# A change to a kernel

A Trainium2 kernel in Tile. Each change is traced through the code before it is run; then its result is given, and at the end why.

## The inputs

From the reference program:

~~~python
kernel_name = 'mk_gnn_preln_d2_gnn_r8_844b83'
~~~

The reference program's inputs, by name, type and shape:

~~~text
x: float32 [6250, 512]
src: int32 [100000]
dst: int32 [100000]
edge_attr_8: float32 [100000, 8]
L0_gnn_W: float32 [512, 512]
L0_gnn_b: float32 [512]
L0_gnn_w_att_src: float32 [8, 64]
L0_gnn_w_att_dst: float32 [8, 64]
L1_gnn_W_self: float32 [512, 512]
L1_gnn_W_neigh: float32 [512, 512]
L1_gnn_bias: float32 [512]
L1_gnn_gamma: float32 [512]
L1_gnn_beta: float32 [512]
~~~

## The kernel

This version passes the check below. Parts that the changes do not touch are left out, as marked.

~~~python
from contextlib import ExitStack
import concourse.bass as bass
import concourse.tile as tile
from concourse import mybir
from concourse.bass import ds
from concourse._compat import with_exitstack
FT = mybir.dt.float32
FR = mybir.dt.float32r
I32 = mybir.dt.int32
AF = mybir.ActivationFunctionType
OP = mybir.AluOpType
AX = mybir.AxisListType
N, D, E, H = 6250, 512, 100000, 8
NT = 50
NP = 51 * 128
SPARE = 50
NQ = 4
NL = 196
ES = NL * 128
T = 3
NW = 66
M = 64
PADE = E + 25440
PADROW = NP - 1
TS = 8
NS = NW + TS
RW = 520
AW = 521
XW = 516
CH = 10
BIG = 1.0e38
EPS = 1e-5
@with_exitstack
# ... lines 34 to 40 stand in the diff
    ed_d = dram("ed_d", [NT * 128, H])
    pen_d = dram("pen_d", [NQ, ES + 128])
    acc0_d = dram("acc0_d", [NP, AW])
    acc1_d = dram("acc1_d", [NP, D])
    x1_d = dram("x1_d", [NP, XW])
    h1_d = dram("h1_d", [NP, D])
    con = ctx.enter_context(tc.tile_pool(name="con", bufs=1))
    ps = ctx.enter_context(tc.tile_pool(name="ps", bufs=1, space=bass.MemoryType.PSUM))
    def bank(tag, bufs=1):
        return ps.tile([128, 512], FT, name="ps_" + tag, tag=tag, bufs=bufs)
    A.preload_act_table_set("natural_log_exp_and_others")
    jp = con.tile([128, 128], I32, name="jp")
    G.iota(jp, pattern=[[1, 128]], base=0, channel_multiplier=-1)
    ident = con.tile([128, 128], FT, name="ident")
    V.tensor_scalar(ident, jp, 0.0, None, op0=OP.is_equal)
    iota = con.tile([128, 256], FT, name="iota")
    G.iota(iota, pattern=[[1, 256]], base=0, channel_multiplier=0, allow_small_or_imprecise_dtypes=True)
    kj = con.tile([128, 128], FT, name="kj")
    V.tensor_scalar(kj, jp, -1.0, None, op0=OP.mult)
# ... lines 60 to 63 left out
    diag = con.tile([128, H + 1], FT, name="diag")
    V.tensor_reduce(diag[:, 0:H], ident.rearrange("p (q c) -> p c q", q=4)[:, 0:H, :], axis=AX.X, op=OP.add)
    V.tensor_copy(diag[:, H:H + 1], diag[:, 0:1])
    rhsf = []
    for i in range(2):
        t_ = con.tile([128, H + 1], FT, name=f"rhsf{i}")
        V.tensor_copy(t_, diag)
        rhsf.append(t_)
    exs = []
    for i in range(2):
        t_ = con.tile([128, 2, T, 2, H + 1], FT, name=f"ex{i}")
        V.memset(t_, 1.0)
        exs.append(t_)
    edb = []
    for i in range(3):
        t_ = con.tile([128, 2, 64], FT, name=f"edb{i}")
        G.memset(t_, 0.0)
        edb.append(t_)
    pcol = con.tile([128, 1], FT, name="pcol")
    V.tensor_scalar(pcol, jp[:, 0:1], -1.0, None, op0=OP.mult)
    zrow = con.tile([128, D + 16], FT, name="zrow")
    G.memset(zrow, 0.0)
    for r0, n in ((N, 128), (N + 128, 128), (N + 256, NP - N - 256)):
        A.dma_start(acc0_d[r0:r0 + n, :], zrow[:n, 0:AW])
        A.dma_start(acc1_d[r0:r0 + n, :], zrow[:n, 0:D])
    A.dma_start(pen_d[:, ES:ES + 128], zrow[0:NQ, 0:128])
    ones2 = con.tile([2, 128], FR, name="ones2")
    V.tensor_copy(ones2, ones[0:2, :])
    def split_rows(pool, src, name):
        b2 = pool.tile([2, D], FT, name=name + "_b2")
        A.dma_start(b2, bass.AP(tensor=src.tensor, offset=src.offset, ap=[[0, 2], [1, D]]))
        hi = pool.tile([2, D], FR, name=name + "_hi")
        V.tensor_copy(hi, b2)
        lo = pool.tile([2, D], FT, name=name + "_lo")
        V.tensor_tensor(out=lo, in0=b2, in1=hi.bitcast(FT), op=OP.subtract)
        V.tensor_scalar(b2, hi.bitcast(FT), ident[0:2, 0:1], None, op0=OP.mult)
        rows = con.tile([2, D], FR, name=name + "_rows")
        V.scalar_tensor_tensor(rows, lo, ident[0:2, 1:2], b2, op0=OP.mult, op1=OP.add)
        return rows
    def split_weight(pool, w, name):
        raw = pool.tile([128, 4, D], FT, name=name + "_raw", tag="wraw")
        A.dma_start(raw, w.rearrange("(k p) o -> p k o", p=128))
        hi = pool.tile([128, 4, D], FR, name=name + "_whi")
        lo = pool.tile([128, 4, D], FR, name=name + "_wlo")
        for k in range(4):
# ... lines 109 to 115 stand in the diff
        A.activation(y, v, AF.Ln)
        A.activation(y, y, AF.Exp, scale=-0.5)
        yield
        t_ = pool.tile([128, n], FT, name=name + "_t")
        V.tensor_tensor(out=t_, in0=y, in1=y, op=OP.mult)
        yield
        V.tensor_tensor(out=t_, in0=t_, in1=v, op=OP.mult)
# ... lines 123 to 131 stand in the diff
    rpos = con.tile([128, NW], FT, name="rpos")
    btab = con.tile([1, NQ, NW], I32, name="btab")
    tab = con.tile([1, 128], I32, name="tab")
    flag = con.tile([1, 1], I32, name="flag")
    ms = con.tile([128, 1], FT, name="ms")
    V.memset(ms, -BIG)
    V.memset(dsr[:, NW - 1], -1.0)
    V.memset(shp[:, :, 0:1], 0.0)
    st = {}
    pro = ExitStack()
    wp = pro.enter_context(tc.tile_pool(name="wp", bufs=1))
    dpool = pro.enter_context(tc.tile_pool(name="dpool", bufs=2))
    whi, wlo = split_weight(wp, wt0, "w0")
    brow0 = split_rows(wp, b0, "b0")
    watt = wp.tile([128, 2, D], FT, name="watt")
    for i, w in enumerate((wsrc, wdst)):
        A.dma_start(watt[:, i], bass.AP(tensor=w.tensor, offset=w.offset, ap=[[0, 128], [1, D]]))
    GN = 5
    NG = NT // GN
    xg, mvg, rsg, nbg = {}, {}, {}, {}
    def load_x(g):
        xg[g] = dpool.tile([128, GN, D], FT, name="xg", bufs=4)
        if g == 0:
            for i in range(GN):
                S.dma_start(xg[g][:, i], x[i * 128:(i + 1) * 128])
        else:
            S.dma_start(xg[g], x[g * GN * 128:(g + 1) * GN * 128].rearrange("(t p) d -> p t d", p=128))
# ... lines 159 to 161 left out
    ip = pro.enter_context(tc.tile_pool(name="ip", bufs=1))
    dn = ip.tile([125, 800], I32, name="dn")
    A.dma_start(dn, dstp[1:1 + E].rearrange("(p e) -> p e", p=125))
    dp = ip.tile([125, 800], I32, name="dp")
    A.dma_start(dp, dstp[0:E].rearrange("(p e) -> p e", p=125))
    bqi = ip.tile([128, 3], I32, name="bqi")
    A.dma_start(bqi, bass.AP(tensor=dstp.tensor, offset=dstp.offset + 1 + E // 4, ap=[[0, 128], [E // 4, 3]]),
                allow_slow_non_contiguous=True)
# ... lines 170 to 175 left out
    sint = ip.tile([1, 4], I32, name="sint")
    sreg = {}
    def i_convert():
        G.tensor_copy(dnf, dn)
        G.tensor_copy(dpf, dp)
# ... lines 181 to 185 left out
    def i_count():
        junk = ip.tile([125, 800], FT, name="junk")
        for q in range(1, NQ):
            V.tensor_scalar(junk, dnf, blo[0:125, q:q + 1], 0.0, op0=OP.is_lt, op1=OP.add,
                            accum_out=cnt[0:125, q:q + 1])
        V.scalar_tensor_tensor(junk, dpf, 0.0, dnf, op0=OP.add, op1=OP.is_gt, accum_out=cnt[0:125, 0:1])
    def i_starts():
        p = bank("s")
        P.matmul(p[:, 0:4], ones, cnt, start=True, stop=True)
        V.tensor_copy(csum, p[:, 0:4])
        V.tensor_copy(sint, csum[0:1, :])
    sn = ip.tile([98, NQ, 2, 128], I32, name="sn")
    dnn = ip.tile([98, NQ, 2, 128], I32, name="dnn")
    dpp = ip.tile([98, NQ, 2, 128], I32, name="dpp")
    def i_load():
        for q in range(NQ):
            sreg[q] = 0 if q == 0 else S.value_load(sint[0:1, q:q + 1], min_val=0, max_val=E)
            for t_, src, o in ((sn, srcp, 0), (dnn, dstp, 1), (dpp, dstp, 0)):
                S.dma_start(t_[:, q], src[ds(sreg[q] + o, ES)].rearrange("(f p e) -> p f e", p=98, e=128))
    snf = ip.tile([98, NQ, 2, 128], FT, name="snf")
    dnnf = ip.tile([98, NQ, 2, 128], FT, name="dnnf")
    dppf = ip.tile([98, NQ, 2, 128], FT, name="dppf")
    def i_float():
        G.tensor_copy(snf, sn)
        G.tensor_copy(dnnf, dnn)
        G.tensor_copy(dppf, dpp)
    dstt = ip.tile([128, NQ, NL], FT, name="dstt")
    def i_turn(srcs, dest, f):
        p = bank("z")
        pv = p[:, 0:392].rearrange("p (q t) -> p q t", q=4)
        for q in range(NQ):
            P.transpose(pv[:, q], srcs[:, q, f], ident[0:98, 0:98])
        A.activation(dest[:, :, f * 98:f * 98 + 98], pv, AF.Copy)
# ... lines 219 to 225 stand in the diff
    br = ip.tile([1, NQ, NW], FT, name="br")
    bmx = ip.tile([1, NQ], FT, name="bmx")
    bbs = ip.tile([128, NQ, NW], FT, name="bbs")
    dfb = ip.tile([128, NQ, NW], FT, name="dfb")
    def i_base():
        V.tensor_copy(dfr, dstt[0:1, :, 0:NL:T])
        V.tensor_scalar(bmx, bhi[0:1, :], -float(M), 0.0, op0=OP.add, op1=OP.max)
        V.tensor_tensor(out=br, in0=dfr, in1=bmx.unsqueeze(2).to_broadcast([1, NQ, NW]), op=OP.min)
        V.memset(br[:, 0, 0:1], 0.0)
        V.tensor_copy(btab, br)
    def i_spread():
        for row, dest in ((br, bbs), (dfr, dfb)):
            p = bank("z")
            pv = p[:, 0:NQ * NW]
            P.matmul(pv, ones[0:1, :], row.rearrange("p q w -> p (q w)"), start=True, stop=True)
            V.tensor_copy(dest.rearrange("p q w -> p (q w)"), pv)
    def i_rel():
        w = NW - 1
        for q in range(NQ):
            p_, q2 = divmod(q, 2)
            V.tensor_tensor(out=dsr[:, 0:w, p_, :, q2], in0=dstt[:, q, 0:w * T].rearrange("p (w j) -> p w j", j=T),
                            in1=bbs[:, q, 0:w].unsqueeze(2).to_broadcast([128, w, T]), op=OP.subtract)
            V.tensor_tensor(out=dsr[:, w, p_, 0:1, q2], in0=dstt[:, q, w * T:w * T + 1], in1=bbs[:, q, w:w + 1],
                            op=OP.subtract)
    def i_shift():
        for q in range(NQ):
            p_, q2 = divmod(q, 2)
            r = slice(64 * q2, 64 * q2 + 64)
            V.tensor_tensor(out=shp[r, p_, 1:NW], in0=bbs[r, q, 1:NW], in1=bbs[r, q, 0:NW - 1], op=OP.subtract)
        rf = ip.tile([128, NW], FT, name="rf")
        rm = ip.tile([128, NW], FT, name="rm")
        V.memset(rpos, 0.0)
        for q in range(NQ):
            r = slice(32 * q, 32 * q + 32)
            V.tensor_tensor(out=rf[r, 1:NW], in0=dfb[r, q, 1:NW], in1=bbs[r, q, 0:NW - 1], op=OP.subtract)
            V.tensor_scalar(rm[r, 1:NW], rf[r, 1:NW], float(M - 1), None, op0=OP.is_le)
            V.scalar_tensor_tensor(rpos[r, 1:NW], rf[r, 1:NW], float(M * q + 1), rm[r, 1:NW], op0=OP.add, op1=OP.mult)
        V.tensor_scalar(rpos, rpos, -1.0, None, op0=OP.add)
    R = 64
    sl = {}
    def i_slot1():
        r1 = ip.tile([R, 2], FT, name="r1")
        V.tensor_scalar(r1[:, 0:1], pcol[0:R], 128.0, None, op0=OP.mult)
        V.tensor_scalar(r1[:, 1:2], pcol[0:R], 128.0, 128.0, op0=OP.mult, op1=OP.add)
# ... lines 270 to 279 left out
        V.tensor_tensor(out=kc, in0=kc, in1=it, op=OP.mult)
# ... lines 281 to 285 left out
        V.tensor_tensor(out=rk[:, 1:2], in0=rk[:, 1:2], in1=late, op=OP.add)
# ... lines 287 to 289 left out
    def i_slot2():
# ... lines 291 to 298 left out
        rs = ip.tile([R, 2], FT, name="rs")
        V.tensor_copy(rs, p2[0:R, 0:2])
        u = ip.tile([R, 1], FT, name="u")
        V.tensor_tensor(out=u, in0=rs[:, 1:2], in1=pcol[0:R], op=OP.subtract)
        sl.update(rs=rs, u=u)
    def i_slot3():
# ... lines 305 to 310 left out
        V.tensor_tensor(out=tm, in0=tm, in1=iota[0:R, 0:R], op=OP.add)
        tcol = ip.tile([R, 1], FT, name="tcol")
        V.scalar_tensor_tensor(ur, tm, 1.0, ident[0:R, 0:R], op0=OP.mult, op1=OP.mult, accum_out=tcol)
        oh = ip.tile([R, 128], FT, name="oh_s")
        V.tensor_scalar(oh, iota[0:R, 0:128], tcol, None, op0=OP.is_equal)
        r50 = ip.tile([R, 1], FT, name="r50")
        V.tensor_scalar(r50, sl["rs"][:, 0:1], -float(SPARE), None, op0=OP.add)
# ... lines 318 to 329 left out
        V.tensor_tensor(out=wn, in0=wn, in1=b1.unsqueeze(2).to_broadcast([1, NQ, NW]), op=OP.min)
        V.tensor_tensor(out=wn, in0=wn, in1=br, op=OP.subtract)
# ... lines 332 to 334 left out
        V.tensor_tensor(out=d4, in0=bhi[0:1], in1=blo[0:1], op=OP.subtract)
# ... lines 336 to 341 left out
        V.tensor_tensor(out=d4, in0=s5[:, 1:5], in1=s5[:, 0:4], op=OP.subtract)
# ... lines 343 to 353 left out
            mvg[g] = dpool.tile([128, GN, 2], FT, name="mv")
# ... lines 355 to 357 left out
    def scales(g):
        mv = mvg.pop(g)
# ... lines 360 to 371 left out
    def turn(t):
        hn = st.pop(("hn", t))
        pt = bank("t")
# ... lines 375 to 382 left out
    def mult(t):
# ... lines 384 to 387 left out
        P.matmul(pm, ones2, brow0, start=False, stop=True)
# ... lines 389 to 393 left out
        G.tensor_tensor(out=pr, in0=hr[:, None, 0:D].to_broadcast([128, 2, D]), in1=watt, op=OP.mult)
        st["pr", t] = (pr, hr)
    def heads(t):
        pr, hr = st.pop(("pr", t))
        V.tensor_reduce(hr[:, D:RW + H], pr.rearrange("p a (h d) -> p (a h) d", d=64), axis=AX.X, op=OP.add)
        S.dma_start(h0_d[t * 128:(t + 1) * 128, :], hr[:, 0:RW])
        S.dma_start(ed_d[t * 128:(t + 1) * 128, :], hr[:, RW:RW + H])
    def run(gen):
        for _ in gen:
            pass
    steps.pop(0)()
    for g in range(2):
        for i in range(GN):
            stats(g, i)
        run(scales(g))
    work = []
    def fill(n):
        while work and n:
            try:
                next(work[0])
                n -= 1
            except StopIteration:
                work.pop(0)
    for t in range(-3, NT + 2):
        g, i = divmod(t, GN)
        if t >= 0 and i == 0 and g + 3 < NG:
            load_x(g + 3)
        if t + 3 < NT:
            norm(t + 3)
        if 0 <= t + 2 < NT:
            turn(t + 2)
        fill(1)
        if 2 <= t:
            heads(t - 2)
        fill(1)
        if 0 <= t < NT:
            if g + 2 < NG:
                stats(g + 2, i)
                if i == GN - 1:
                    work.append(scales(g + 2))
            mult(t)
        fill(1)
        if t % 2 == 1 and steps:
            steps.pop(0)()
    while steps:
        steps.pop(0)()
    dbg = getattr(tc, "dbg", None)
    if dbg:
# ... lines 442 to 451 stand in the diff
    def base(k, q):
# ... lines 453 to 458 stand in the diff
            for j in range(njof(k)):
                for q2 in range(2):
# ... lines 461 to 474 stand in the diff
            for h in range(4):
                P.transpose(pv[:, h], av[0:NQ * nt, h0 + h], ident[0:NQ * nt, 0:NQ * nt])
            A.activation(at[:, h0:h0 + 4, 0:NQ * nt], pv, AF.Copy)
    def load_edges(k):
        n = njof(k) * 128
        eb = edb[k % 3]
        for q in range(NQ):
            p, q2 = divmod(q, 2)
            S.dma_start(eb[64 * q2:64 * q2 + 64, p, 32 * q2:32 * q2 + H], ed_d[ds(base(k, q), M), :])
        PEN[k] = pn = lp.tile([128, T * 128 + 1], FT, name="pn", bufs=4)
        for q in range(NQ):
            S.dma_start(pn[32 * q:32 * q + 32, 0:n + 1],
                        bass.AP(tensor=pen_d.tensor, offset=pen_d.offset + q * (ES + 128) + k * T * 128,
# ... lines 488 to 494 stand in the diff
                            in1=dsr[:, k].rearrange("p a j b -> p (a j b)").unsqueeze(2).to_broadcast([128, 4 * T, M]),
                            op=OP.is_equal)
        else:
            for p in range(2):
                V.tensor_tensor(out=oh[:, p, 0], in0=iota[:, None, 0:M].to_broadcast([128, 2, M]),
                                in1=dsr[:, k, p, 0, :].unsqueeze(2).to_broadcast([128, 2, M]), op=OP.is_equal)
    def carry_sel(k):
# ... lines 502 to 545 stand in the diff
        nt = min(CH * T, NL - c * CH * T)
        at = AT[c][:, :, 0:NQ * nt].rearrange("p h (q t) -> p q t h", q=NQ)
        for p in range(2):
            A.activation(ex[:, p, 0:nj, :, 0:H],
# ... lines 550 to 613 stand in the diff
            p, q2 = divmod(q, 2)
            i_ = S.dma_start(acc[ds(base(k, q), M), :], WS[k][64 * q2:64 * q2 + 64, p, 0:width])
# ... lines 616 to 629 stand in the diff
        SA[s] = (r, sa, sx)
    def slot_run(s):
# ... lines 632 to 692 stand in the diff
    gb = wp1.tile([128, 2, D], FT, name="gb")
    for i, v in enumerate((gamma1, beta1)):
        A.dma_start(gb[:, i], bass.AP(tensor=v.tensor, offset=v.offset, ap=[[0, 128], [1, D]]))
    WS.clear()
    def sums1(k):
        nj = njof(k)
        onehot(k)
        oh = OHs.pop(k)
        if k:
            carry_sel(k)
        WS[k] = ws = lp.tile([128, 2, D], FT, name="ws", bufs=3)
        for p in range(2):
            g_ = GT.pop((k, p))
            w = bank("w", 3)
            for j in range(nj):
                for q2 in range(2):
                    r = slice(64 * q2, 64 * q2 + 64)
                    P.matmul(w[r, :], oh[:, p, j, q2], g_[:, j, q2, :], start=(j == 0), stop=False, skip_group_check=True)
            if k:
                P.matmul(w, CS[k][:, p], WS[k - 1][:, p, :], start=False, stop=True, skip_group_check=True)
# ... lines 713 to 720 stand in the diff
        S.dma_start(sx, x1_d[ds(r, 128), :])
        SA[s] = (r, sa, sx)
    def slot1_turn(s):
        r, sa, sx = SA.pop(s)
        hs = lp.tile([128, D], FT, name="hs")
        A.activation(hs, sx[:, 0:D], AF.Relu, scale=sx[:, D + 1:D + 2], bias=sx[:, D + 2:D + 3])
        A.activation(sa, sa, AF.Copy, scale=sx[:, D:D + 1])
        parts = []
        for i, (src, tag) in enumerate(((hs, "t"), (sa, "z"))):
            pt = bank(tag)
            for k in range(4):
                P.transpose(pt[:, k * 128:k * 128 + 128], src[:, k * 128:k * 128 + 128], ident)
            hi = lp.tile([128, 4, 128], FR, name=f"hi{i}")
            A.activation(hi.rearrange("p k n -> p (k n)"), pt, AF.Copy)
            lo = lp.tile([128, 4, 128], FR, name=f"lo{i}")
            V.tensor_tensor(out=lo.rearrange("p k n -> p (k n)"), in0=pt,
                            in1=hi.rearrange("p k n -> p (k n)").bitcast(FT), op=OP.subtract)
            parts.append((hi, lo))
        SA[s] = (r, sx, parts)
    def slot1_mult(s):
        r, sx, ((hh, hl), (nh, nl)) = SA.pop(s)
        pm = bank("b")
        last = [False]
        product(pm, hh, hl, wsh, wsl, last)
        product(pm, nh, nl, wnh, wnl, last)
        P.matmul(pm, ones2, rows1, start=False, stop=True)
        s6 = lp.tile([128, 6], FT, name="s6_1")
        V.bn_stats(s6, pm)
        mv = lp.tile([128, 2], FT, name="mv_1")
        V.bn_aggr(mv, s6)
        g_ = rstd_of(lp, mv[:, 1:2], 1, "s1")
        try:
            while True:
                next(g_)
        except StopIteration as e_:
            y = e_.value
        nb = lp.tile([128, 1], FT, name="nb1")
        V.scalar_tensor_tensor(nb, mv[:, 0:1], -1.0, y, op0=OP.mult, op1=OP.mult)
        o = lp.tile([128, D], FT, name="o1")
        A.activation(o, pm, AF.Identity, scale=y, bias=nb)
        V.tensor_tensor(out=o, in0=o, in1=gb[:, 0], op=OP.mult)
        V.tensor_tensor(out=sx[:, 0:D], in0=sx[:, 0:D], in1=gb[:, 1], op=OP.add)
        V.tensor_tensor(out=o, in0=o, in1=sx[:, 0:D], op=OP.add)
        S.dma_start(out[ds(r, 128), :], o)
    breg.clear()
    for k in range(3):
        for q in range(NQ):
            base(k, q)
    gather(0, h1_d, D)
    for k in range(NW):
        if k + 1 < NW:
            gather(k + 1, h1_d, D)
        if k:
            slot1_load(k - 1)
            slot1_turn(k - 1)
        sums1(k)
        store(k, acc1_d, D)
        if k:
            slot1_mult(k - 1)
    for s in range(NW - 1, NS):
        slot1_load(s)
# ... lines 782 to 787 stand in the diff
    import numpy as np
    c = np.ascontiguousarray
    src, dst = np.asarray(src), np.asarray(dst)
    return dict(
        x=np.pad(np.asarray(x), ((0, NP - N), (0, 0))),
        srcp=np.pad(src, (0, PADE - E)),
        dstp=np.pad(dst, (1, PADE - E), constant_values=(-1, PADROW)),
        attrp=np.pad(np.asarray(edge_attr_8), ((0, PADE - E), (0, 0))),
        wt0=c(np.asarray(L0_gnn_W).T), b0=c(L0_gnn_b), wsrc=c(L0_gnn_w_att_src).reshape(-1),
        wdst=c(L0_gnn_w_att_dst).reshape(-1), wts=c(np.asarray(L1_gnn_W_self).T), wtn=c(np.asarray(L1_gnn_W_neigh).T),
        bias1=c(L1_gnn_bias), gamma1=c(L1_gnn_gamma), beta1=c(L1_gnn_beta))
def kernel(**inputs):
    import numpy as np
    import concourse.bacc as bacc
    from concourse.bass_utils import run_bass_kernel_spmd
    arrays = layout(**inputs)
    nc = bacc.Bacc("TRN2", target_bir_lowering=False, num_devices=1)
    args = [nc.dram_tensor(k, arrays[k].shape, mybir.dt.from_np(arrays[k].dtype), kind="ExternalInput").ap() for k in _INS]
    out = nc.dram_tensor("out", (NP, D), FT, kind="ExternalOutput").ap()
# ... lines 807 to 810 left out
~~~

## The check

Each version is built for the chip and then run in the instruction-level simulator with its race detector on. The run must end, and the outputs must be finite and agree with the reference within bounds. A version can fail by a data race, a semaphore race, a deadlock, NaN or inf, wrong values, a read of memory that it has not written, or a refusal by the build. The simulator fills memory that was never written with NaN and refuses most reads of bytes that still belong to an earlier tile. Tile gives a tile its slot at its first write; tiles of one tag take their slots in the order in which the code first writes them, while other ready work may be reordered; a deadlock over slots is found when the kernel is built.

## Change 1, to the kernel above

~~~diff
--- before.py
+++ after.py
@@ -34,7 +34,8 @@
 def gnn_kernel(ctx, tc, x, srcp, dstp, attrp, wt0, b0, wsrc, wdst, wts, wtn, bias1, gamma1, beta1, out):
     nc = tc.nc
     V, A, G, S, P = nc.vector, nc.scalar, nc.gpsimd, nc.sync, nc.tensor
-    ctx.enter_context(tc.manual_schedule())
+    order = ExitStack()
+    order.enter_context(tc.manual_schedule())
     def dram(name, shape, dt=FT):
         return nc.dram_tensor(name, shape, dt, kind="Internal").ap()
     h0_d = dram("h0_d", [NT * 128, RW])
@@ -109,7 +110,7 @@
             A.activation(hi[:, k], raw[:, k], AF.Copy)
             V.tensor_tensor(out=lo[:, k], in0=raw[:, k], in1=hi[:, k].bitcast(FT), op=OP.subtract)
         return hi, lo
-    def rstd_of(pool, var, n, name):
+    def rstd_of(pool, var, n, name, dest=None):
         v = pool.tile([128, n], FT, name=name + "_v")
         V.tensor_scalar(v, var, EPS, None, op0=OP.add)
         y = pool.tile([128, n], FT, name=name + "_y")
@@ -123,9 +124,11 @@
         yield
         V.tensor_scalar(t_, t_, -0.5, 1.5, op0=OP.mult, op1=OP.add)
         yield
-        V.tensor_tensor(out=y, in0=y, in1=t_, op=OP.mult)
-        yield
-        return y
+        if dest is None:
+            dest = y
+        V.tensor_tensor(out=dest, in0=y, in1=t_, op=OP.mult)
+        yield
+        return dest
     idx = con.tile([128, NQ, NL], I32, name="idx")
     dsr = con.tile([128, NW, 2, T, 2], FT, name="dsr")
     shp = con.tile([128, 2, NW], FT, name="shp")
@@ -219,7 +222,7 @@
     def i_pen():
         pen = ip.tile([98, NQ, 2, 128], FT, name="pen_n")
         G.tensor_tensor(out=pen, in0=dnnf, in1=dppf, op=OP.subtract)
-        V.tensor_scalar(pen, pen, 1.0, -BIG, op0=OP.min, op1=OP.mult)
+        V.tensor_scalar(pen, pen, 0.0, -BIG, op0=OP.is_gt, op1=OP.mult)
         for q in range(NQ):
             S.dma_start(pen_d[q, 0:ES].rearrange("(f p e) -> p f e", p=98, e=128), pen[:, q])
     dfr = ip.tile([1, NQ, NW], FT, name="dfr")
@@ -442,10 +445,9 @@
         dbg(locals())
     pro.close()
     lay0 = ExitStack()
-    gp = lay0.enter_context(tc.tile_pool(name="gp", bufs=5))
+    gp = lay0.enter_context(tc.tile_pool(name="gp", bufs=6))
     lp = lay0.enter_context(tc.tile_pool(name="lp", bufs=2))
-    ap_ = lay0.enter_context(tc.tile_pool(name="ap", bufs=2))
-    GT, OHs, OHTs, PEN, AT, ZP, MF, MR, EX, AA, WS, WC, CS = ({} for _ in range(13))
+    GT, OHs, OHTs, PEN, AN, AT, ZP, E_, PB, MF, MR, EX, AA, WS, WC, CS, F9, SA = ({} for _ in range(18))
     breg = {}
     def njof(k):
         return T if k < NW - 1 else 1
@@ -453,6 +455,8 @@
         if (k, q) not in breg:
             breg[k, q] = S.value_load(btab[0:1, q, k:k + 1], min_val=0, max_val=N - M)
         return breg[k, q]
+    def step(gen):
+        return next(gen, None)
     def gather(k, table, width):
         for p in range(2):
             GT[k, p] = g_ = gp.tile([128, T, 2, width], FT, name="g")
@@ -461,14 +465,17 @@
                     c = k * T + j
                     G.indirect_dma_start(out=g_[:, j, q2, :], out_offset=None, in_=table,
                                          in_offset=bass.IndirectOffsetOnAxis(ap=idx[:, 2 * p + q2, c:c + 1], axis=0))
-    def attr_chunk(c):
+    def attr_load(c):
         nt = min(CH * T, NL - c * CH * T)
-        an = ap_.tile([NQ * CH * T, 1024], FT, name="an", bufs=1)
+        AN[c] = an = lp.tile([NQ * CH * T, 1024], FT, name="an", bufs=1)
         for q in range(NQ):
             S.dma_start(an[q * nt:(q + 1) * nt, :],
                         attrp[ds(sreg[q] + c * CH * T * 128, nt * 128), :].rearrange("(t e) h -> t (e h)", e=128))
-        AT[c] = at = ap_.tile([128, H, NQ * CH * T], FT, name="at")
-        av = an.rearrange("t (e h) -> t h e", h=H)
+    def attr_turn(c):
+        nt = min(CH * T, NL - c * CH * T)
+        AT[c] = at = lp.tile([128, H, NQ * CH * T], FT, name="at")
+        AT.pop(c - 2, None)
+        av = AN.pop(c).rearrange("t (e h) -> t h e", h=H)
         for h0 in range(0, H, 4):
             pt = bank("t")
             pv = pt[:, 0:4 * NQ * nt].rearrange("p (h t) -> p h t", h=4)
@@ -488,7 +495,7 @@
                                 ap=[[0, 32], [1, n + 1]]))
     def onehot(k):
         nj = njof(k)
-        OHs[k] = oh = lp.tile([128, 2, T, 2, M], FT, name="oh", bufs=3)
+        OHs[k] = oh = lp.tile([128, 2, T, 2, M], FT, name="oh", bufs=4)
         if nj == T:
             V.tensor_tensor(out=oh.rearrange("p a j b n -> p (a j b) n"),
                             in0=iota[:, None, 0:M].to_broadcast([128, 4 * T, M]),
@@ -502,44 +509,53 @@
         CS[k] = cs = lp.tile([128, 2, 128], FT, name="cs")
         for p in range(2):
             V.tensor_scalar(cs[:, p], kj, shp[:, p, k:k + 1], None, op0=OP.is_equal)
-    def front(k):
+    def front_turn(k, p):
         nj = njof(k)
-        onehot(k)
-        oh = OHs[k]
-        oht = lp.tile([128, 2, T * 128], FT, name="oht", bufs=1)
-        for p in range(2):
-            pt = bank("t")
-            for j in range(nj):
-                P.transpose(pt[:, j * 128:j * 128 + 128], oh[:, p, j].rearrange("e b n -> e (b n)"), ident)
-            A.activation(oht[:, p, 0:nj * 128], pt[:, 0:nj * 128], AF.Copy)
+        if p == 0:
+            OHTs[k] = lp.tile([128, 2, T * 128], FT, name="oht", bufs=1)
+        pt = bank("t")
+        for j in range(nj):
+            P.transpose(pt[:, j * 128:j * 128 + 128], OHs[k][:, p, j].rearrange("e b n -> e (b n)"), ident)
+        A.activation(OHTs[k][:, p, 0:nj * 128], pt[:, 0:nj * 128], AF.Copy)
+    def front_dst(k):
+        n = njof(k) * 128
+        oht = OHTs.pop(k)
         ZP[k] = z = bank("z")
         for p in range(2):
-            P.matmul(z[64 * p:64 * p + 64, 0:nj * 128], edb[k % 3][:, p, :], oht[:, p, 0:nj * 128], start=True, stop=False,
+            P.matmul(z[64 * p:64 * p + 64, 0:n], edb[k % 3][:, p, :], oht[:, p, 0:n], start=True, stop=False,
                      skip_group_check=True)
-    def soft(k):
+    def soft_src(k):
         nj = njof(k)
-        n = nj * 128
         z = ZP.pop(k)
-        for p in range(2):
-            for j in range(nj):
+        for j in range(nj):
+            for p in range(2):
                 for q2 in range(2):
                     r = 64 * p + 32 * q2
                     P.matmul(z[r:r + H, j * 128:j * 128 + 128], GT[k, p][:, j, q2, D:RW], ident, start=False, stop=True,
                              skip_group_check=True)
-        e = lp.tile([128, T * 128], FT, name="e")
-        A.activation(e[:, 0:n], z[:, 0:n], AF.Copy)
+        E_[k] = e = lp.tile([128, T * 128], FT, name="e")
+        A.activation(e[:, 0:nj * 128], z[:, 0:nj * 128], AF.Copy)
+    def soft_max(k):
+        nj = njof(k)
+        n = nj * 128
+        e, pn = E_.pop(k), PEN.pop(k)
         V.scalar_tensor_tensor(e[:, 0:n], e[:, 0:n], 0.2, e[:, 0:n], op0=OP.mult, op1=OP.max)
-        pn = PEN.pop(k)
+        yield
         MF[k] = mf = lp.tile([128, T * 128], FT, name="mf", bufs=3)
         V.tensor_tensor_scan(mf[:, 0:n], pn[:, 0:n], e[:, 0:n], ms if k == 0 else MF[k - 1][:, T * 128 - 1:T * 128],
                              op0=OP.add, op1=OP.max)
+        yield
         MR[k] = mr = lp.tile([128, T * 128], FT, name="mr", bufs=3)
-        V.tensor_tensor_scan(mr[:, n - 1::-1] if n == T * 128 else mr[:, n - 1::-1], pn[:, n:0:-1], mf[:, n - 1::-1], ms,
-                             op0=OP.add, op1=OP.max)
+        V.tensor_tensor_scan(mr[:, n - 1::-1], pn[:, n:0:-1], mf[:, n - 1::-1], ms, op0=OP.add, op1=OP.max)
+        yield
         V.tensor_tensor(out=e[:, 0:n], in0=e[:, 0:n], in1=mr[:, 0:n], op=OP.subtract)
-        pb = bank("b")
+        PB[k] = pb = bank("b")
         for j in range(nj):
             P.transpose(pb[:, j * 128:j * 128 + 128], e[:, j * 128:j * 128 + 128], ident)
+        yield
+    def soft_exp(k):
+        nj = njof(k)
+        pb = PB.pop(k)
         EX[k] = ex = exs[k % 2]
         AA[k] = aa = lp.tile([128, 2, T, 2, H], FT, name="aa")
         c, kk = divmod(k, CH)
@@ -550,64 +566,83 @@
                          pb.rearrange("p (j q c) -> p j q c", q=4, c=32)[:, 0:nj, 2 * p:2 * p + 2, 0:H], AF.Exp)
             V.tensor_tensor(out=aa[:, p, 0:nj], in0=ex[:, p, 0:nj, :, 0:H],
                             in1=at[:, 2 * p:2 * p + 2, kk * T:kk * T + nj, :].rearrange("p b j h -> p j b h"), op=OP.mult)
-    def rescale(k):
+    def factor(k):
+        if k < 1:
+            return
         fd = lp.tile([128, 2], FT, name="fd")
         V.tensor_scalar(fd[:, 0:1], MF[k - 1][:, T * 128 - 1:T * 128], MR[k][:, 0:1], 0.0, op0=OP.subtract, op1=OP.min)
         A.activation(fd[:, 1:2], fd[:, 0:1], AF.Exp)
+        MF.pop(k - 1)
+        MR.pop(k)
+        yield
+        rs = lp.tile([128, 256], FT, name="rsel", bufs=1)
+        V.tensor_scalar(rs, iota, rpos[:, k:k + 1], None, op0=OP.is_equal)
+        yield
         rh = rhsf[k % 2]
         V.tensor_scalar(rh[:, 0:H], diag[:, 0:H], fd[:, 1:2], None, op0=OP.mult)
-        rs = lp.tile([128, 256], FT, name="rsel", bufs=1)
-        V.tensor_scalar(rs, iota, rpos[:, k:k + 1], None, op0=OP.is_equal)
         pf = bank("f")
         pv = pf[:, 0:32].rearrange("p (a c) -> p a c", a=2)[:, :, 0:H + 1]
         for p in range(2):
             P.matmul(pv[:, p], rs[:, p * 128:p * 128 + 128], rh, start=(p == 0), stop=True, skip_group_check=True)
-        f9 = lp.tile([128, 2, H + 2], FT, name="f9")
+        yield
+        F9[k] = f9 = lp.tile([128, 2, H + 2], FT, name="f9")
         V.tensor_scalar(f9[:, :, H + 1], pv[:, :, H], -1.0, 1.0, op0=OP.mult, op1=OP.add)
+        yield
         V.tensor_tensor(out=f9[:, :, 0:H + 1], in0=pv, in1=f9[:, :, H + 1:H + 2].to_broadcast([128, 2, H + 1]), op=OP.add)
-        WC[k - 1] = wc = lp.tile([128, 2, AW], FT, name="wc", bufs=1)
+        yield
+    def rescale(k):
+        f9 = F9.pop(k)
+        WC[k] = wc = lp.tile([128, 2, AW], FT, name="wc", bufs=1)
         ws = WS[k - 1]
         V.tensor_tensor(out=wc[:, :, 0:D].rearrange("p a (h d) -> p a h d", h=H),
                         in0=ws[:, :, 0:D].rearrange("p a (h d) -> p a h d", h=H),
                         in1=f9[:, :, 0:H].unsqueeze(3).to_broadcast([128, 2, H, D // H]), op=OP.mult)
         V.tensor_tensor(out=wc[:, :, D:AW], in0=ws[:, :, D:AW], in1=f9[:, :, 0:H + 1], op=OP.mult)
     NA = 2
-    def sums(k):
+    BK, SV = {}, {}
+    def message(k, p, part):
         nj = njof(k)
-        oh, ex, aa = OHs.pop(k), EX.pop(k), AA.pop(k)
-        WS[k] = ws = lp.tile([128, 2, AW], FT, name="ws", bufs=3)
-        psum_s = bank("s")
-        sv = psum_s[:, 0:32].rearrange("p (a c) -> p a c", a=2)[:, :, 0:H + 1]
-        for p in range(2):
-            g_ = GT.pop((k, p))
-            gv = g_.rearrange("p j b c -> p (j b) c")
-            av = aa[:, p].rearrange("p j b h -> p (j b) h")
-            nd = 2 * nj - (NA if nj == T else 0)
-            for t0 in range(0, nd, 2):
+        gv = GT[k, p].rearrange("p j b c -> p (j b) c")
+        av = AA[k][:, p].rearrange("p j b h -> p (j b) h")
+        nd = 2 * nj - (NA if nj == T else 0)
+        if part < 2:
+            for t0 in range(2 * part, min(nd, 2 * part + 2), 2):
                 x4 = gv[:, t0:t0 + 2, 0:D].rearrange("p t (h d) -> p t h d", h=H)
                 V.tensor_tensor(out=x4, in0=x4, in1=av[:, t0:t0 + 2].unsqueeze(3).to_broadcast([128, 2, H, D // H]),
                                 op=OP.mult)
+        else:
             for t_ in range(nd, 2 * nj):
                 for h in range(H):
                     A.activation(gv[:, t_, h * 64:h * 64 + 64], gv[:, t_, h * 64:h * 64 + 64], AF.Copy,
                                  scale=av[:, t_, h:h + 1])
-            w = bank("w", 3)
-            for j in range(nj):
-                for q2 in range(2):
-                    r = slice(64 * q2, 64 * q2 + 64)
-                    P.matmul(w[r, :], oh[:, p, j, q2], g_[:, j, q2, 0:D], start=(j == 0), stop=False, skip_group_check=True)
-                    P.matmul(sv[r, p], oh[:, p, j, q2], ex[:, p, j, q2], start=(j == 0 and p == 0), stop=False,
-                             skip_group_check=True)
-            if k:
-                P.matmul(w, CS[k][:, p], WC[k - 1][:, p, 0:D], start=False, stop=True, skip_group_check=True)
-                P.matmul(sv[:, p], CS[k][:, p], WC[k - 1][:, p, D:AW], start=False, stop=True, skip_group_check=True)
-            A.activation(ws[:, p, 0:D], w, AF.Copy)
-        A.activation(ws[:, :, D:AW], sv, AF.Copy)
-        WC.pop(k - 1, None)
-        CS.pop(k, None)
-        MF.pop(k - 1, None)
-        MR.pop(k, None)
-        WS.pop(k - 2, None)
+    def add_up(k, p, j):
+        oh, ex, g_ = OHs[k], EX[k], GT[k, p]
+        if j == 0:
+            BK[p] = bank("w", 3)
+            if p == 0:
+                SV[k] = bank("s")[:, 0:32].rearrange("p (a c) -> p a c", a=2)[:, :, 0:H + 1]
+        w, sv = BK[p], SV[k]
+        for q2 in range(2):
+            r = slice(64 * q2, 64 * q2 + 64)
+            P.matmul(w[r, :], oh[:, p, j, q2], g_[:, j, q2, 0:D], start=(j == 0), stop=False, skip_group_check=True)
+        for q2 in range(2):
+            r = slice(64 * q2, 64 * q2 + 64)
+            P.matmul(sv[r, p], oh[:, p, j, q2], ex[:, p, j, q2], start=(j == 0 and p == 0), stop=False,
+                     skip_group_check=True)
+    def finish(k, p):
+        w, sv = BK.pop(p), SV[k]
+        if k:
+            P.matmul(w, CS[k][:, p], WC[k][:, p, 0:D], start=False, stop=True, skip_group_check=True)
+            P.matmul(sv[:, p], CS[k][:, p], WC[k][:, p, D:AW], start=False, stop=True, skip_group_check=True)
+        if p == 0:
+            WS[k] = lp.tile([128, 2, AW], FT, name="ws", bufs=3)
+        A.activation(WS[k][:, p, 0:D], w, AF.Copy)
+        GT.pop((k, p))
+        if p:
+            A.activation(WS[k][:, :, D:AW], sv, AF.Copy)
+            for d_ in (OHs, EX, AA, SV, WC, CS):
+                d_.pop(k, None)
+            WS.pop(k - 2, None)
     acc_st = {}
     def store(k, acc, width):
         for q in range(NQ):
@@ -616,14 +651,14 @@
             for qq in range(q):
                 tc.declare_no_dep(i_.ins, acc_st[k, qq].ins, reason="rows of another stream")
             acc_st[k, q] = i_
-            if k + 3 < NW:
-                base(k + 3, q)
+            if k + 4 < NW:
+                base(k + 4, q)
             else:
                 S.nop()
-    SA = {}
-    def slot_load(s):
-        r = S.value_load(tab[0:1, s:s + 1], min_val=0, max_val=SPARE * 128)
-        sa = lp.tile([128, AW], FT, name="sa", bufs=1)
+    def slot_load(s, r=None):
+        if r is None:
+            r = S.value_load(tab[0:1, s:s + 1], min_val=0, max_val=SPARE * 128)
+        sa = lp.tile([128, AW], FT, name="sa0")
         S.dma_start(sa, acc0_d[ds(r, 128), :])
         sx = lp.tile([128, XW], FT, name="sx", bufs=3)
         S.dma_start(sx[:, 0:D], x[ds(r, 128), :])
@@ -632,61 +667,119 @@
         r, sa, sx = SA.pop(s)
         r9 = lp.tile([128, H + 1], FT, name="r9")
         V.tensor_scalar(r9, sa[:, D:AW], 1.0, None, op0=OP.max)
+        yield
         V.reciprocal(r9, r9)
+        yield
         xo = lp.tile([128, D], FT, name="xo", bufs=1)
         V.tensor_tensor(out=xo.rearrange("p (h d) -> p h d", h=H), in0=sa[:, 0:D].rearrange("p (h d) -> p h d", h=H),
                         in1=r9[:, 0:H].unsqueeze(2).to_broadcast([128, H, D // H]), op=OP.mult)
+        yield
         V.tensor_tensor(out=sx[:, 0:D], in0=sx[:, 0:D], in1=xo, op=OP.add)
+        yield
         s6 = lp.tile([128, 6], FT, name="s6_0")
         V.bn_stats(s6, sx[:, 0:D])
+        yield
         mv = lp.tile([128, 2], FT, name="mv_0")
         V.bn_aggr(mv, s6)
-        g_ = rstd_of(lp, mv[:, 1:2], 1, "s0")
-        try:
-            while True:
-                next(g_)
-        except StopIteration as e_:
-            y = e_.value
+        yield
+        y = yield from rstd_of(lp, mv[:, 1:2], 1, "s0", sx[:, D + 1:D + 2])
         V.tensor_copy(sx[:, D:D + 1], r9[:, H:H + 1])
-        V.tensor_copy(sx[:, D + 1:D + 2], y)
         V.scalar_tensor_tensor(sx[:, D + 2:D + 3], mv[:, 0:1], -1.0, y, op0=OP.mult, op1=OP.mult)
         V.memset(sx[:, D + 3:D + 4], 0.0)
+        yield
         hh = lp.tile([128, D], FT, name="hh")
         A.activation(hh, sx[:, 0:D], AF.Relu, scale=sx[:, D + 1:D + 2], bias=sx[:, D + 2:D + 3])
         S.dma_start(h1_d[ds(r, 128), :], hh)
         S.dma_start(x1_d[ds(r, 128), :], sx)
-    gather(0, h0_d, RW)
-    attr_chunk(0)
-    load_edges(0)
-    load_edges(1)
-    front(0)
-    for k in range(NW):
-        if k + 1 < NW:
-            gather(k + 1, h0_d, RW)
-        if k + 2 < NW:
-            load_edges(k + 2)
-        if k % CH == CH - 3 and (k // CH + 1) * CH < NW:
-            attr_chunk(k // CH + 1)
-        if k:
+    def none():
+        return iter(())
+    attr_load(0)
+    for q in range(NQ):
+        base(0, q)
+    for k in range(2):
+        gather(k, h0_d, RW)
+    for k in range(-3, NS + 2):
+        on = 0 <= k < NW
+        n, m = k + 1, k + 2
+        sl_ = slot_run(k - 2) if 0 <= k - 2 < NS else none()
+        mx = soft_max(n) if 0 <= n < NW else none()
+        fc = factor(n) if 0 <= n < NW else none()
+        c, kk = divmod(k, CH)
+        if 0 <= k + 3 < NW:
+            load_edges(k + 3)
+        if 0 <= k - 1 < NS:
             slot_load(k - 1)
-        soft(k)
-        if k + 1 < NW:
-            front(k + 1)
-        if k:
-            carry_sel(k)
-            rescale(k)
-        sums(k)
-        store(k, acc0_d, AW)
-        if k:
-            slot_run(k - 1)
-    for s in range(NW - 1, NS):
-        slot_load(s)
-        slot_run(s)
+        if kk == CH - 4 and 0 <= k and (c + 1) * CH < NW:
+            attr_load(c + 1)
+        if 0 <= n < NW:
+            soft_src(n)
+        if on:
+            message(k, 0, 0)
+            message(k, 0, 2)
+        step(sl_)
+        step(mx)
+        step(sl_)
+        if on:
+            add_up(k, 0, 0)
+            message(k, 0, 1)
+        step(mx)
+        if 0 <= m < NW:
+            front_turn(m, 0)
+        step(sl_)
+        step(mx)
+        if on:
+            add_up(k, 0, 1)
+            if k:
+                rescale(k)
+        step(fc)
+        step(sl_)
+        step(mx)
+        step(fc)
+        if on:
+            message(k, 1, 0)
+            add_up(k, 0, 2) if njof(k) == T else None
+        step(fc)
+        step(sl_)
+        if 0 <= m < NW:
+            front_turn(m, 1)
+            front_dst(m)
+        if 0 <= n < NW:
+            soft_exp(n)
+        if on:
+            message(k, 1, 2)
+            message(k, 1, 1)
+            finish(k, 0)
+            add_up(k, 1, 0)
+        step(sl_)
+        step(fc)
+        step(sl_)
+        step(fc)
+        if on and njof(k) == T:
+            add_up(k, 1, 1)
+        if 0 <= k + 3 < NW:
+            onehot(k + 3)
+        step(sl_)
+        if 0 <= n < NW and n:
+            carry_sel(n)
+        step(sl_)
+        if on:
+            if njof(k) == T:
+                add_up(k, 1, 2)
+            finish(k, 1)
+            store(k, acc0_d, AW)
+        if k == -2 or (kk == CH - 2 and 0 <= k and (c + 1) * CH < NW):
+            attr_turn(0 if k < 0 else c + 1)
+        for _ in sl_:
+            pass
+        for _ in fc:
+            pass
+        if k >= -1 and k + 3 < NW:
+            gather(k + 3, h0_d, RW)
     lay0.close()
     lay1 = ExitStack()
+    wp1 = ctx.enter_context(tc.tile_pool(name="wp1", bufs=1))
     gp = lay1.enter_context(tc.tile_pool(name="gp1", bufs=6))
     lp = lay1.enter_context(tc.tile_pool(name="lp1", bufs=2))
-    wp1 = lay1.enter_context(tc.tile_pool(name="wp1", bufs=1))
     wsh, wsl = split_weight(wp1, wts, "ws1")
     wnh, wnl = split_weight(wp1, wtn, "wn1")
     rows1 = split_rows(wp1, bias1, "b1")
@@ -713,8 +806,9 @@
             A.activation(ws[:, p], w, AF.Copy)
         CS.pop(k, None)
         WS.pop(k - 2, None)
-    def slot1_load(s):
-        r = S.value_load(tab[0:1, s:s + 1], min_val=0, max_val=SPARE * 128)
+    def slot1_load(s, r=None):
+        if r is None:
+            r = S.value_load(tab[0:1, s:s + 1], min_val=0, max_val=SPARE * 128)
         sa = lp.tile([128, D], FT, name="sa")
         S.dma_start(sa, acc1_d[ds(r, 128), :])
         sx = lp.tile([128, XW], FT, name="sx", bufs=3)
@@ -782,6 +876,100 @@
         slot1_turn(s)
         slot1_mult(s)
     lay1.close()
+    order.close()
+    lp = ctx.enter_context(tc.tile_pool(name="lp2", bufs=2))
+    fv = nc.values_load(flag[0:1, 0:1], min_val=0, max_val=1)
+    with tc.If(fv > 0):
+        NE = -(-E // 128)
+        mx_d = dram("mx_d", [NT * 128, H])
+        rows = lp.tile([128, AW], FT, name="grow", bufs=1)
+        V.memset(rows, 0.0)
+        low = lp.tile([128, H], FT, name="glow", bufs=1)
+        V.memset(low, -BIG)
+        with tc.For_i(0, NT * 128, 128) as r:
+            S.dma_start(acc0_d[ds(r, 128), :], rows)
+            S.dma_start(acc1_d[ds(r, 128), :], rows[:, 0:D])
+            S.dma_start(mx_d[ds(r, 128), :], low)
+        def fetch(dest, table, ix):
+            G.indirect_dma_start(out=dest, out_offset=None, in_=table,
+                                 in_offset=bass.IndirectOffsetOnAxis(ap=ix, axis=0))
+        def put(table, ix, src):
+            G.indirect_dma_start(out=table, out_offset=bass.IndirectOffsetOnAxis(ap=ix, axis=0), in_=src, in_offset=None)
+        def ends(r):
+            ix = lp.tile([128, 2], I32, name="gix")
+            S.dma_start(ix[:, 0:1], srcp[ds(r, 128)].rearrange("(p o) -> p o", o=1), allow_slow_non_contiguous=True)
+            S.dma_start(ix[:, 1:2], dstp[ds(r + 1, 128)].rearrange("(p o) -> p o", o=1), allow_slow_non_contiguous=True)
+            V.tensor_scalar(ix[:, 1:2], ix[:, 1:2], NT * 128 - 1, None, op0=OP.min)
+            df = lp.tile([128, 1], FT, name="gdf")
+            V.tensor_copy(df, ix[:, 1:2])
+            pt = bank("t")
+            P.transpose(pt[:, 0:128], df.to_broadcast([128, 128]), ident)
+            eq = lp.tile([128, 128], FT, name="geq")
+            V.tensor_scalar(eq, pt[:, 0:128], df, None, op0=OP.is_equal)
+            return ix, eq
+        def logit(ix):
+            hg = lp.tile([128, RW], FT, name="ghg")
+            fetch(hg, h0_d, ix[:, 0:1])
+            e = lp.tile([128, H], FT, name="ge")
+            fetch(e, ed_d, ix[:, 1:2])
+            V.tensor_tensor(out=e, in0=e, in1=hg[:, D:RW], op=OP.add)
+            V.scalar_tensor_tensor(e, e, 0.2, e, op0=OP.mult, op1=OP.max)
+            return hg, e
+        def add_rows(acc, ix, eq, src, width):
+            cur = lp.tile([128, AW], FT, name="gcur")
+            fetch(cur[:, 0:width], acc, ix[:, 1:2])
+            w = bank("w", 3)
+            P.matmul(w, eq, src[:, 0:D], start=True, stop=True)
+            V.tensor_tensor(out=cur[:, 0:D], in0=cur[:, 0:D], in1=w, op=OP.add)
+            if width > D:
+                w2 = bank("s")
+                P.matmul(w2[:, 0:width - D], eq, src[:, D:width], start=True, stop=True)
+                V.tensor_tensor(out=cur[:, D:width], in0=cur[:, D:width], in1=w2[:, 0:width - D], op=OP.add)
+            put(acc, ix[:, 1:2], cur[:, 0:width])
+        with tc.For_i(0, NE * 128, 128) as r:
+            ix, eq = ends(r)
+            hg, e = logit(ix)
+            pen = lp.tile([128, 128], FT, name="gpen")
+            V.tensor_scalar(pen, eq, BIG, -BIG, op0=OP.mult, op1=OP.add)
+            mh = lp.tile([128, H], FT, name="gmh")
+            et = lp.tile([128, 128], FT, name="get")
+            for h in range(H):
+                pz = bank("z")
+                P.transpose(pz[:, 0:128], e[:, h:h + 1].to_broadcast([128, 128]), ident)
+                V.tensor_tensor(out=et, in0=pz[:, 0:128], in1=pen, op=OP.add)
+                V.tensor_reduce(mh[:, h:h + 1], et, axis=AX.X, op=OP.max)
+            mc = lp.tile([128, H], FT, name="gmc")
+            fetch(mc, mx_d, ix[:, 1:2])
+            V.tensor_tensor(out=mc, in0=mc, in1=mh, op=OP.max)
+            put(mx_d, ix[:, 1:2], mc)
+        with tc.For_i(0, NE * 128, 128) as r:
+            ix, eq = ends(r)
+            hg, e = logit(ix)
+            mc = lp.tile([128, H], FT, name="gmc")
+            fetch(mc, mx_d, ix[:, 1:2])
+            V.tensor_tensor(out=e, in0=e, in1=mc, op=OP.subtract)
+            ms_ = lp.tile([128, AW], FT, name="gms")
+            A.activation(ms_[:, D:D + H], e, AF.Exp)
+            V.memset(ms_[:, D + H:AW], 1.0)
+            ga = lp.tile([128, H], FT, name="gat")
+            S.dma_start(ga, attrp[ds(r, 128), :])
+            V.tensor_tensor(out=ga, in0=ga, in1=ms_[:, D:D + H], op=OP.mult)
+            V.tensor_tensor(out=ms_[:, 0:D].rearrange("p (h d) -> p h d", h=H),
+                            in0=hg[:, 0:D].rearrange("p (h d) -> p h d", h=H),
+                            in1=ga.unsqueeze(2).to_broadcast([128, H, D // H]), op=OP.mult)
+            add_rows(acc0_d, ix, eq, ms_, AW)
+        with tc.For_i(0, NT * 128, 128) as r:
+            slot_load(-1, r)
+            run(slot_run(-1))
+        with tc.For_i(0, NE * 128, 128) as r:
+            ix, eq = ends(r)
+            hg = lp.tile([128, D], FT, name="ghh")
+            fetch(hg, h1_d, ix[:, 0:1])
+            add_rows(acc1_d, ix, eq, hg, D)
+        with tc.For_i(0, NT * 128, 128) as r:
+            slot1_load(-1, r)
+            slot1_turn(-1)
+            slot1_mult(-1)
 _INS = ["x", "srcp", "dstp", "attrp", "wt0", "b0", "wsrc", "wdst", "wts", "wtn", "bias1", "gamma1", "beta1"]
 def layout(x, src, dst, edge_attr_8, L0_gnn_W, L0_gnn_b, L0_gnn_w_att_src, L0_gnn_w_att_dst, L1_gnn_W_self,
            L1_gnn_W_neigh, L1_gnn_bias, L1_gnn_gamma, L1_gnn_beta):
~~~

### Trace

1. Hunks in order.
 (a) `manual_schedule` moves from `ctx` to `order`, closed by `order.close()` before the final block.
 (b) `rstd_of` gains `dest`.
 (c) `i_pen` uses `is_gt` instead of `min`.
 (d) `gp` goes from 5 to 6 buffers; `ap_` disappears, so `an` and `at` live in `lp`.
 (e) `attr_chunk` splits into `attr_load` and `attr_turn`.
 (f) `oh` gets 4 buffers; `front`, `soft`, `rescale` and `sums` split into `front_turn`, `front_dst`, `soft_src`, `soft_max`, `soft_exp`, `factor`, `rescale`, `message`, `add_up` and `finish`.
 (g) `store` preloads `base(k + 4, q)`; `slot_load` takes `r` and uses tag `sa0`; `slot_run` becomes a generator.
 (h) A new main loop runs `k` from -3 to `NS + 1` = 75.
 (i) `wp1` moves to `ctx`; `slot1_load` takes `r`.
 (j) A `tc.If` fallback with `For_i` loops is appended.

2. (b), (c). `V.tensor_tensor(out=dest, in0=y, in1=t_)` with `dest = sx[:, D + 1:D + 2]` writes the column that `tensor_copy` used to write, and returns it for the product in `sx[:, D + 2:D + 3]`. The other callers pass no `dest` and still get `y`. For a difference of 0 or a positive integer, `min(d,1)` and `d>0` agree, so the penalty is 0 or -BIG as before. For a negative one the new form gives 0. Both close.

3. (d) space. `g` is 3·2·520·4 = 12480 bytes, six make 74880. The large `lp` tags sum to: `oh` 12288, `ws` 12504, `mf` and `mr` 9216, `pn` 6160, `at` 7680, `an` 4096, `wc` 4168, `e` 3072, `oht` 3072, `sa0` 4168, `sx` 6192, `hh` 4096, `xo` 2048, `cs` 2048 and about 2 KiB more, near 83 KB. The constants are near 20 KB. The sum is far below the roughly 208 KiB that the Trainium skill's SBUF page calls usable.

4. PSUM banks: tags `s`, `z`, `t`, `b`, `f` one each and `w` three make eight, the whole of PSUM. Can `z` be retaken early? In trip k, `soft_src(k+1)` finishes with `A.activation(e, z)` before `front_dst(k+2)` takes the bank. `b` is written by the fourth `soft_max` step and read by `soft_exp` in the same trip. Tile serializes the slot reuse.

5. Loop start by hand. k=-3: `load_edges(0)`, `onehot(0)`. k=-2: `load_edges(1)`, `front_turn(0,0)`, `front_turn(0,1)`, `front_dst(0)`, `onehot(1)`, `attr_turn(0)` after the earlier `attr_load(0)`. k=-1: n=0, `soft_src(0)` reads `ZP[0]` and `GT[0,·]`, gathered before the loop; `soft_max(0)` uses `ms`; `soft_exp(0)` reads `AT[0]`; `gather(2)` takes slots 5 and 6 of `g`. k=0: `message(0,..)`, `add_up`, `finish`; then `gather(3)` reuses the slots of `GT[0,·]`, whose last reads stand above it. Each name is written before its use.

6. Generator counts. `soft_max` has four parts and gets four `step(mx)`. Does `factor` read `MR[n]` too early? Its first `step(fc)` follows the third `step(mx)`, which wrote `mr`. `MR.pop(k)` there leaves the local `mr` usable in part four. `factor` gets five steps and a drain, so `F9[k+1]` stands by the end of trip k, and `rescale(k+1)` pops it in the next trip. `rescale(0)` is skipped by `if k:`.

7. Middle trip k=30. `edb[(33) % 3]` = `edb[0]` is overwritten by `load_edges(33)`; its old reader `front_dst(30)` ran in trip 28. `onehot(33)` takes the `oh` slot of 29, whose reads ended in trip 29. `exs[31 % 2]` is written by `soft_exp(31)`, while `add_up(30, ..)` reads `exs[0]`. `CS[31]` is made in trip 30 and used in trip 31. For attributes, `attr_load(c+1)` runs at kk=6, `attr_turn` at kk=8, and first use is `soft_exp` of the new chunk at kk=9. These close.

8. Accumulation in `sv`: `start` only at j=0, p=0, once for rows 0–63 and once for 64–127. The skill's PSUM page says that `first_mm` clears a whole bank over the written quadrants, so the p=1 columns find clear bits and overwrite. `finish(k,0)` stands before `add_up(k,1,0)` and uses no start. Sound.

9. `message` parts against `add_up`: with nj=3, `nd` = 6 - 2 = 4; part 0 scales t=0,1 (j=0), part 1 t=2,3 (j=1), part 2 t=4,5 (j=2). Each j is scaled before its `add_up`: `add_up(k, 0, 1)` follows `message(k, 0, 1)`, and `add_up(k, 1, 1)` follows `message(k, 1, 1)`.

10. Last edge trip, k = 65 = NW - 1. `njof(65)` returns 1. Which `add_up` calls have j above 0? `add_up(k, 0, 2) if njof(k) == T else None` is skipped. `if on and njof(k) == T: add_up(k, 1, 1)` is skipped. `if njof(k) == T: add_up(k, 1, 2)` is skipped. But the call after the third `step(mx)` is
 `if on:` / `add_up(k, 0, 1)` / `if k: rescale(k)`,
 with no `njof` test. `add_up` itself tests only `j == 0`, for taking banks.

11. Follow `add_up(65, 0, 1)`. It reads `oh[:, 0, 1, q2]`, `g_[:, 1, q2, 0:D]` and `ex[:, 0, 1, q2]`. Who writes the first? `onehot(65)` takes the branch `else`, writing only `oh[:, p, 0]`; the j=1 bytes of this fresh tile are never written under it, and the slot was that of `OHs[61]`. Who writes the second? `gather` has `for j in range(njof(k))`, so only j=0; the slot was that of `GT[62, 0]`. `message(65,0,1)` has range(2, min(2, 4), 2), which is empty, and writes nothing. `ex` is a constant-pool tile, so its j=1 bytes are merely stale. The matmuls into `w` and `sv` therefore read bytes that still belong to earlier tiles, with certainty. Were that read allowed, the stale messages would be added to window 65 and the values would be wrong.

12. Remaining places. `slot_load(k-1)` comes after `store(k-1)`; `slot_run(73)` falls at k=75, the last trip; `sa0` with two buffers holds `slot_load(k-1)` beside `slot_run(k-2)`. `wp1` opens before the `lay1` pools, so closing `lay1` leaves it at the bottom. In the `tc.If` block the tiles `rows` and `low` are memset first, `ms_` is fully written before `add_rows`, and `lp` is rebound to `lp2` before `slot_run`. Its engines are legal: the PSUM reads are by V, one PSUM operand each. Lines that compute `flag` are left out. Registers held by `base` grow by four; the Trainium skill gives no count.

13. Weighing. No build refusal shows up in the printed lines. The one certain fault is the unguarded `add_up(k, 0, 1)` at k=65, met on every schedule before the outputs are compared. The forecast is a refused read of bytes of an earlier tile in `oh` or `g`; wrong values would come only behind it.

Verdict before the run: it reads memory that it has not written, or goes out of bounds (chance of passing: 4 in 100).

### Result

The version read memory that it had not written, or went out of bounds.

~~~text
RuntimeError: Attempt to read data for sbuf tensor oh_19132 (id: 2078) accessed memory that's potentially conflicting with
  - oh_18075 (line 498, id: 1977)
~~~

## Trying a fix

Steps 10 and 11 found it: `oh_19132` (id 2078) fits the tile of `onehot(65)`, and `oh_18075` (id 1977), made at line 498, an earlier holder of its slot, `OHs[61]` by the four-buffer count. The `add_up(k, 0, 1)` call needs the missing `njof(k) == T` test.

~~~diff
--- before.py
+++ after.py
@@ -729,5 +729,6 @@
         step(mx)
         if on:
-            add_up(k, 0, 1)
+            if njof(k) == T:
+                add_up(k, 0, 1)
             if k:
                 rescale(k)
~~~

With the test, trip 65 issues only j=0, which `onehot(65)` and `gather(65, ..)` write; the other three calls with j above 0 are guarded already, and `message` has empty ranges there. `rescale(k)` stays outside the test, so `finish` still finds `WC[65]`. No tile or space is added. What remains is a fault behind the first, in the late slot trips, layer 1 or the appended `tc.If` block, none of it visible in the printed lines. Chance of passing: 87 in 100.

The patched version passed the check.

The patch cures the fault: `add_up` is no longer called for the unwritten j = 1, and the simulator check passes, though the patched version was not run on a chip. It adds no order and gives up nothing, since window 65 has no second group. A test inside `add_up` itself would serve as well. The forecast's doubts about the late slot trips, layer 1 and the `tc.If` block brought no failure. For the `tc.If` block that shows only that it builds: the lines that compute `flag` are left out, so the text does not show whether the check ran its body.

## Why change 1 failed

The rule is the checker's own: most reads of bytes that still belong to an earlier tile are refused, and the message shows that this one is. That j must stay below `njof(k)` comes from the code. Before the change, `for j in range(nj)` in `sums` kept to it. A chip would not object, but the two extra j = 1 products per bank would add stale messages and weights to window 65 of streams 0 and 1, so harm follows from the code (not run).

The trace in hindsight. The forecast was right. Steps 10 and 11 decided it, by the real cause.

Step 12 is false in "the PSUM reads are by V": the fallback also calls `slot1_turn` and `slot1_mult`, where `A.activation(hi.rearrange("p k n -> p (k n)"), pt, AF.Copy)` and `A.activation(o, pm, AF.Identity, scale=y, bias=nb)` read PSUM on A.

Step 2's "The other callers pass no `dest`" rested partly on the left-out body of `scales`. The pass of the patched version settles, for the simulator, that the build accepts its space, banks and registers. No second fault showed.

To carry over. When a loop over a variable count is unrolled into single calls by index, run the short last trip and check that every call with an index above 0 is bounded by that trip's count.
